# A change to a kernel

A Trainium2 kernel in raw Bass. Each change is traced through the code before it is run; then its result is given, and at the end why.

## The inputs

The reference program's inputs, by name, type and shape:

~~~text
x: float32 [50000, 96]
src: int32 [50000]
dst: int32 [50000]
edge_attr_32: float32 [50000, 32]
L0_gnn_W: float32 [96, 96]
L0_gnn_b: float32 [96]
L1_gnn_W1_msg: float32 [96, 96]
L1_gnn_W1_edge: float32 [32, 96]
L1_gnn_W1_root: float32 [96, 96]
L1_gnn_b1: float32 [96]
L1_gnn_W2_msg: float32 [96, 96]
L1_gnn_W2_edge: float32 [32, 96]
L1_gnn_W2_root: float32 [96, 96]
L1_gnn_b2: float32 [96]
L2_gnn_W: float32 [96, 96]
L2_gnn_b: float32 [96]
L3_gnn_W: float32 [96, 96]
L3_gnn_att_src: float32 [96]
L3_gnn_att_dst: float32 [96]
L3_gnn_bias: float32 [96]
~~~

## The kernel

This version passes the check below. Parts that the changes do not touch are left out, as marked.

~~~python
import numpy as np
import concourse.bass as bass
from concourse import mybir
from contextlib import ExitStack
F32 = mybir.dt.float32
I32 = mybir.dt.int32
F16 = mybir.dt.float16
ALU = mybir.AluOpType
ACT = mybir.ActivationFunctionType
D = 96
DE = 32
Q = 8
# ... lines 13 to 17 left out
NCH = K // Q
# ... lines 19 to 36 left out
    def sem(self, name):
        self.sems.append(self.enter_context(self.nc.semaphore(name)))
        return self.sems[-1]
# ... lines 40 to 49 left out
def clear(sp, sems):
# ... lines 51 to 53 left out
    for first, last in zip(firsts, lasts):
        sp.sem_clear(range(first, last + 1))
def turn(pe, psum, tile_of, n, ident):
    for q in range(n):
        last = pe.transpose(psum[0:D, q * 128:(q + 1) * 128], tile_of(q), ident[:, :])
    return last
# ... lines 60 to 71 left out
def norm_stats(dve, tile_of, n, st, mv, u, done):
# ... lines 73 to 75 left out
    for q in range(n):
        last = dve.bn_aggr(mv[:, u, q, :], st[:, q, :])
    last.then_inc(done, 1)
# ... lines 79 to 81 left out
def norm_apply(act, tile_of, out_of, rstd, shift, u, n):
    for q in range(n):
        last = act.activation(out_of(q), tile_of(q), ACT.Identity, bias=shift[:, u, q:q + 1],
                              scale=rstd[:, u, q:q + 1])
    return last
def segment_kernel(nc, x, x_t, src_k, dst_ext, dst_before, starts, edge_k, W0, b0, W1m, W1e, W1r, b1, W2m, W2e, W2r, b2,
                   Wg, bg, Wa, att, ba, out):
    ctx = ExitStack()
    with ctx:
        def sb(name, shape, dt=F32):
            return ctx.enter_context(nc.sbuf_tensor(name, shape, dt))
        def sem(name):
            return ctx.enter_context(nc.semaphore(name))
# ... lines 95 to 103 left out
        k.sem = sem
        first, second, third, fourth, fifth = (ctx.enter_context(Stage(nc)) for _ in range(5))
        k.ident = sb("ident", [128, 128])
        k.before = sb("before", [128, 128])
# ... lines 108 to 118 left out
        k.lastok = sb("lastok", [128, K])
# ... lines 120 to 123 left out
        k.through = sb("through", [D, 128])
# ... lines 125 to 129 left out
        numbering(nc, k, first, src_k, dst_ext)
        k.O = sb("O", [128, K + 1, D])
        entry(nc, k, first, x, x_t, dst_before, starts, y0, W0, b0)
        layer0(nc, k, second, first, y0, h0, t1, r1, W1m, W1r, b1)
        first.close()
# ... lines 135 to 142 left out
def numbering(nc, k, stage, src_k, dst_ext):
    EXACT = 3
    ctx = ExitStack()
    with ctx:
        def sb(name, shape, dt=F32):
            return ctx.enter_context(nc.sbuf_tensor("nu_" + name, shape, dt))
        def ps(name):
            return ctx.enter_context(nc.psum_tensor("nu_" + name, [128, 512], F32))
        def sem(name):
            return stage.sem("nu_" + name)
        dcur = sb("dcur", [128, K], I32)
        dnext = sb("dnext", [128, K], I32)
        last = sb("last", [128, K])
# ... lines 156 to 188 left out
        E = sb("E", [128, 2, K])
# ... lines 190 to 234 left out
        def _(dve):
# ... lines 236 to 242 left out
            dve.tensor_scalar(last[:, :], k.next_same[:, :], -1.0, 1.0, ALU.mult, ALU.add)
            dve.drain()
            dve.tensor_tensor_scan(upto[:, :], last[:, :], last[:, :], 0.0, ALU.add, ALU.max)\
               .then_inc(totals, 1)
            dve.drain()
            dve.tensor_tensor(lasts[:, :], upto[:, :], last[:, :], ALU.subtract)
            dve.tensor_copy(lasti[:, :], last[:, :])
# ... lines 250 to 258 left out
            dve.scalar_tensor_tensor(hi[:, :], hi[:, :], 1.0, last[:, :], ALU.add, ALU.mult)
# ... lines 260 to 345 left out
        def _(act):
# ... lines 347 to 356 left out
            act.activation(W[:, 0, K:2 * K], psW1[:, 0:K], ACT.Copy).then_inc(taken, 1)
# ... lines 358 to 379 left out
def entry(nc, k, stage, x, x_t, dst_before, starts, y0, W0, b0):
    RING = 8
    HOT = 4
    NHOT = K // HOT
    ctx = ExitStack()
    with ctx:
        def sb(name, shape, dt=F32):
            return ctx.enter_context(nc.sbuf_tensor("en_" + name, shape, dt))
        def ps(name, banks=1):
            return ctx.enter_context(nc.psum_tensor("en_" + name, [128, banks * 512], F32))
        def sem(name):
            return stage.sem("en_" + name)
# ... lines 392 to 404 left out
        after = sb("after", [128, 128])
# ... lines 406 to 424 left out
        factors = sem("factors")
# ... lines 426 to 467 left out
        def _(dve):
# ... lines 469 to 510 left out
            dve.tensor_tensor(k.lastok[:, :], t[:, 0:K], k.dead[:, :], ALU.subtract)
# ... lines 512 to 555 left out
            dve.reciprocal(inv_out[:, :], inv_out[:, :]).then_inc(factors, 1)
# ... lines 557 to 560 left out
            dve.scalar_tensor_tensor(row[:, :], psA[:, 0:K], 256.0, row[:, :], ALU.mult, ALU.add)\
               .then_inc(factors, 1)
# ... lines 563 to 579 left out
        def _(act):
# ... lines 581 to 591 left out
            act.activation(row[:, :], psB[:, 0:K], ACT.Copy).then_inc(copied_b, 1)
            act.wait_ge(factors, 2)
            for c in range(NCH):
# ... lines 595 to 597 left out
                act.activation(y[:, u, :, ROW], row[:, c * Q:(c + 1) * Q], ACT.Copy)
                act.wait_ge(multiplied, 2 * c + 1)
                for q in range(4):
                    made = act.activation(y[:, u, q, 0:D], psY[0][:, q * 128:q * 128 + D], ACT.Copy,
                                          scale=inv_out[:, c * Q + q:c * Q + q + 1])
                made.then_inc(scaled[0], 1)
        @block.tensor
        def _(pe):
# ... lines 606 to 612 left out
            for c in range(NHOT + 1):
                pe.wait_ge(hot_ready, NHOT + c + 1)
                for q in range(HOT if c < NHOT else 1):
                    first, final = c + q == 0, c == NHOT
                    pe.matmul(psA[:, 0:K], hot_hi[:, c % 2, 0, q, :], hot_lo[:, c % 2, q, :],
                              start=first, stop=final)
                    done = pe.matmul(psB[:, 0:K], hot_hi[:, c % 2, 1, q, :], hot_lo[:, c % 2, q, :],
                                     start=first, stop=final)
# ... lines 621 to 633 left out
def layer0(nc, k, stage, old, y0, hist, t1, r1, Wm, Wr, b):
    SLOTS = 4
    HALF = Q // 2
    ctx = ExitStack()
    with ctx:
        def sb(name, shape, dt=F32):
            return ctx.enter_context(nc.sbuf_tensor("l0_" + name, shape, dt))
        def ps(name, banks):
            return ctx.enter_context(nc.psum_tensor("l0_" + name, [128, banks * 512], F32))
        def sem(name):
            return stage.sem("l0_" + name)
        w = sb("w", [D + 1, 2 * D])
        G = sb("G", [128, SLOTS, Q, YW])
        F = sb("F", [128, 1, YW])
# ... lines 648 to 656 left out
        P = psP[:, :].rearrange("p (q d) -> p q d", q=Q)
        weights = sem("weights")
        gathered = [k.sem(f"l0_gathered{s}") for s in range(SLOTS)]
        kept = [sem(f"kept{s}") for s in range(SLOTS)]
        headed = k.sem("l0_headed")
        ready = sem("ready")
        chained = sem("chained")
# ... lines 664 to 677 left out
        LAST = NCH + 4
        block = ctx.enter_context(nc.Block())
        @block.sync
        def _(sp):
# ... lines 682 to 685 left out
            for t in range(LAST + 1):
                if t < NCH:
                    sp.wait_ge(chained, t + 1)
                    sp.dma_start(rows(hist, t), tile(t)).then_inc(kept[t % SLOTS], 16)
# ... lines 690 to 700 left out
        def _(pool):
            for c in range(NCH):
                s = c % SLOTS
                if c >= SLOTS:
                    pool.wait_ge(joined, c - SLOTS + 1)
                    pool.wait_ge(kept[s], 16 * (c // SLOTS))
# ... lines 707 to 711 left out
            for s in range(SLOTS):
                pool.wait_ge(kept[s], 16 * rounds(NCH, s, SLOTS))
# ... lines 714 to 716 left out
        def _(dve):
            dve.memset(w[D:D + 1, 0:D], 0.0)
            dve.memset(xT[D:D + 1, :], 1.0).then_inc(ready, 1)
            def chain(c):
# ... lines 721 to 732 left out
                done.then_inc(chained, 1)
            def close():
                dve.wait_ge(carried, 1)
                dve.wait_ge(headed, 16)
                dve.tensor_tensor(F[:, 0, 0:ROW], F[:, 0, 0:ROW], psF[:, 0:ROW], ALU.add).then_inc(chained, 1)
            def join(c):
                u, n = c % 2, tiles(c)
                dve.wait_ge(counted, c + 1)
                dve.reciprocal(inv[:, u, 0:n], inv[:, u, 0:n])
                dve.drain()
                if c < NCH:
                    dve.tensor_tensor(inv[:, u, :], inv[:, u, :], k.lastok[:, cols(c)], ALU.mult)
                    dve.drain()
                for q in range(n):
                    at = c * Q + q
                    last = dve.scalar_tensor_tensor(k.O[:, at, :], tile(c)[:, q, 0:D], inv[:, u, q:q + 1],
                                                    k.O[:, at, :], ALU.mult, ALU.add)
                last.then_inc(joined, 1)
                dve.drain()
                norm_stats(dve, lambda q: k.O[:, c * Q + q, :], n, st, mv, u, measured)
            def factors(c):
                u, n = c % 2, tiles(c)
                dve.wait_ge(rooted, c + 1)
                dve.reciprocal(rstd[:, u, 0:n], rstd[:, u, 0:n])
                dve.drain()
                norm_shift(dve, mv, rstd, shift, u, n, factored)
# ... lines 759 to 765 left out
            for t in range(LAST + 1):
# ... lines 767 to 770 left out
                if 2 <= t < NCH + 3:
                    factors(t - 2)
                if 1 <= t < NCH + 2:
                    join(t - 1)
# ... lines 775 to 777 left out
        def _(act):
            def count(c):
                act.wait_ge(chained, c + 1)
                act.activation(inv[:, c % 2, 0:tiles(c)], tile(c)[:, :, COUNT], ACT.Sqrt).then_inc(counted, 1)
            def root(c):
                u, n = c % 2, tiles(c)
                act.wait_ge(measured, c + 1)
                act.activation(rstd[:, u, 0:n], mv[:, u, 0:n, 1], ACT.Sqrt, bias=k.eps[:, :]).then_inc(rooted, 1)
            def apply(c):
                act.wait_ge(factored, c + 1)
                own = lambda q: k.O[:, c * Q + q, :]
                norm_apply(act, own, own, rstd, shift, c % 2, tiles(c)).then_inc(normed, 1)
            def copy(c):
# ... lines 791 to 793 left out
                act.activation(xT[0:D, 0:tiles(c) * 128], psT[0:D, 0:tiles(c) * 128], ACT.Copy).then_inc(copied, 1)
            def take(c):
# ... lines 796 to 799 left out
                act.activation(t_out[:, u, 0:n, :], P[:, 0:n, 0:D], ACT.Copy)
                act.activation(r_out[:, u, 0:n, :], P[:, 0:n, D:2 * D], ACT.Copy).then_inc(taken_lo, 1)
            act.wait_ge(ready, 1)
            for t in range(LAST + 1):
                if 2 <= t < NCH + 3:
                    root(t - 2)
# ... lines 806 to 809 left out
                if 2 <= t < NCH + 3:
                    apply(t - 2)
# ... lines 812 to 814 left out
        def _(pe):
            pe.wait_ge(ready, 1)
            pe.wait_ge(weights, 48)
            def turn_rows(c):
                pe.wait_ge(normed, c + 1)
                if c >= 1:
                    pe.wait_ge(copied, c)
                turn(pe, psT, lambda q: k.O[:, c * Q + q, :], tiles(c), k.ident).then_inc(turned, 1)
            def multiply(c):
                pe.wait_ge(copied, c + 1)
                if c >= 1:
                    pe.wait_ge(taken_lo, c)
                    pe.wait_ge(taken_hi, c)
                for q in range(tiles(c)):
                    last = pe.matmul(P[:, q, 0:2 * D], xT[:, q * 128:(q + 1) * 128], w[:, :], start=True, stop=True)
                last.then_inc(multiplied, 1)
            for t in range(LAST + 1):
                if t == NCH:
                    pe.wait_ge(chained, NCH)
                    pe.matmul(psF[:, 0:ROW], k.carry_from[:, :], tile(NCH - 1)[:, Q - 1, 0:ROW],
                              start=True, stop=True).then_inc(carried, 1)
                if 3 <= t < NCH + 4:
                    multiply(t - 3)
                if 2 <= t < NCH + 3:
                    turn_rows(t - 2)
def layer1(nc, k, stage, old, name, table, root_rows, hist, edge_k, We, to, node):
    first = name == "a"
    SLOTS = 4
    HELD = 3
    ctx = ExitStack()
    with ctx:
        def sb(tag, shape, dt=F32):
            return ctx.enter_context(nc.sbuf_tensor(f"l1{name}_{tag}", shape, dt))
        def ps(tag, banks):
            return ctx.enter_context(nc.psum_tensor(f"l1{name}_{tag}", [128, banks * 512], F32))
        def sem(tag):
            return stage.sem(f"l1{name}_{tag}")
        we = sb("we", [DE, D])
        G = sb("G", [128, SLOTS, Q, D])
        F = sb("F", [128, 1, D])
        R = sb("R", [128, HELD, Q, D])
        edge = sb("edge", [DE, 2, Q // 2 * 128])
        chain_in = sb("chain_in", [D, 128])
        chain_out = sb("chain_out", [D, 129])
        if first:
            w = sb("w", [D + 1, 2 * D])
            xT = sb("xT", [D + 1, Q * 128])
            t_out = sb("t_out", [128, 2, Q, D])
            r_out = sb("r_out", [128, 2, Q, D])
            psT, psP = ps("psT", 2), ps("psP", 4)
            P = psP[:, :].rearrange("p (q d) -> p q d", q=Q)
        else:
            st = sb("st", [128, Q, 6])
            mv = sb("mv", [128, 2, Q, 2])
            lg = sb("lg", [128, 2, Q])
            rstd = sb("rstd", [128, 2, Q])
            shift = sb("shift", [128, 2, Q])
            m = sb("m", [128, Q, D])
            t_out = sb("t_out", [128, 2, Q, 2 * D])
        WAYS = 1 if first else 2
        psE = [ps(f"psE{u}", 2) for u in range(WAYS)]
        E = [half[:, :].rearrange("p (q d) -> p q d", q=Q) for half in psE]
        weights = sem("weights")
        ready = sem("ready")
        gathered = [k.sem(f"l1{name}_gathered{s}") for s in range(SLOTS)]
        kept = [sem(f"kept{s}") for s in range(SLOTS)]
        edge_in = [sem(f"edge_in{u}") for u in range(2)]
        rows_in = [sem(f"rows_in{s}") for s in range(HELD)]
        headed = k.sem(f"l1{name}_headed")
        edged = sem("edged")
        if first:
            added = sem("added")
        chained = sem("chained")
        ends_turned = sem("ends_turned")
        ends_chained = sem("ends_chained")
        carried = sem("carried")
        joined = sem("joined")
        stored = [sem(f"stored{u}") for u in range(2)]
        if first:
            turned, copied, multiplied = sem("turned"), sem("copied"), sem("multiplied")
# ... lines 895 to 903 stand in the diff
            clear(sp, old.sems)
            sp.dma_start(we[:, :], We).then_inc(weights, 16)
            if first:
                Wm, Wr, b = node
                sp.dma_start(w[0:D, 0:D], Wm).then_inc(weights, 16)
                sp.dma_start(w[0:D, D:2 * D], Wr).then_inc(weights, 16)
                sp.dma_start(w[D:D + 1, D:2 * D], b).then_inc(weights, 16)
            def load(c):
                if c < NCH:
                    for h in range(2):
                        if c >= 1:
                            sp.wait_ge(edged, 2 * (c - 1) + h + 1)
                        sp.dma_start(edge[:, h, :], edge_k[c][:, h * 512:(h + 1) * 512]).then_inc(edge_in[h], 16)
                if c >= HELD:
                    sp.wait_ge(turned if first else joined, c - HELD + 1)
                sp.dma_start(R[:, c % HELD, 0:tiles(c), :], rows(root_rows, c)).then_inc(rows_in[c % HELD], 16)
            def store(c):
                u, n = c % 2, tiles(c)
                if first:
                    sp.wait_ge(taken_t, c + 1)
                    sp.dma_start(rows(to[0], c), t_out[:, u, 0:n, :]).then_inc(stored[u], 16)
                    sp.wait_ge(taken_r, c + 1)
                    sp.dma_start(rows(to[1], c), r_out[:, u, 0:n, :]).then_inc(stored[u], 16)
                else:
                    sp.wait_ge(weighted, c + 1)
                    sp.dma_start(rows(to[0], c), t_out[:, u, 0:n, :]).then_inc(stored[u], 16)
            load(0)
            for t in range(LAST + 1):
                if t + 1 <= NCH:
                    load(t + 1)
# ... lines 934 to 941 stand in the diff
        def _(pool):
            for c in range(NCH):
                s = c % SLOTS
                if c >= SLOTS:
                    pool.wait_ge(joined, c - SLOTS + 1)
                    pool.wait_ge(kept[s], 16 * (c // SLOTS))
                for q in range(Q):
                    at = c * Q + q
                    pool.indirect_dma_start(G[:, s, q, :], None, table,
                                            bass.IndirectOffsetOnAxis(k.src[:, at:at + 1], 0))\
                        .then_inc(gathered[s], 16)
            for s in range(SLOTS):
                pool.wait_ge(kept[s], 16 * rounds(NCH, s, SLOTS))
            pool.indirect_dma_start(F[:, 0, :], None, hist, bass.IndirectOffsetOnAxis(k.hrow[:, 0:1], 0))\
                .then_inc(headed, 16)
        @block.vector
        def _(dve):
            if first:
                dve.memset(w[D:D + 1, 0:D], 0.0)
                dve.memset(xT[D:D + 1, :], 1.0)
            dve.memset(chain_out[:, 0:1], 0.0).then_inc(ready, 1)
            def chain(c):
                S = tile(c)
                V = S if first else E[c % WAYS][:, :, 0:D]
                if first:
                    dve.wait_ge(gathered[c % SLOTS], 128 * (c // SLOTS + 1))
                dve.wait_ge(edged, 2 * c + 2)
                if first:
                    dve.tensor_tensor(S, S, E[0][:, :, 0:D], ALU.add).then_inc(added, 1)
                    dve.drain()
                else:
                    if c == 0:
                        dve.tensor_copy(S[:, 0, :], V[:, 0, :])
                    dve.drain()
                for q in range(Q):
                    at = c * Q + q
                    if at:
                        before = S[:, q - 1, :] if q else tile(c - 1)[:, Q - 1, :]
                        done = dve.scalar_tensor_tensor(S[:, q, :], before, k.restart[:, at:at + 1], V[:, q, :],
                                                        ALU.add, ALU.max)
                        if q < Q - 1:
                            dve.drain()
                done.then_inc(chained, 1)
            def close():
                dve.wait_ge(ends_turned, 1)
                dve.tensor_copy(chain_in[:, :], psE[0][0:D, 0:128])
                dve.drain()
                dve.tensor_tensor_scan(chain_out[:, 1:129], k.through[:, :], chain_in[:, :], 0.0, ALU.add, ALU.max)\
                   .then_inc(ends_chained, 1)
                dve.wait_ge(carried, 1)
                dve.wait_ge(headed, 16)
                dve.scalar_tensor_tensor(F[:, 0, :], psE[0][:, 512:512 + D], k.no_carry[:, 0:1], F[:, 0, :],
                                         ALU.add, ALU.max)
                dve.drain()
            def join(c):
# ... lines 997 to 1003 stand in the diff
                                                        R[:, s, q, :], ALU.mult, ALU.add)
                else:
                    last = dve.tensor_tensor(r, F[:, :, :], r, ALU.add)
                dve.drain()
                if first:
                    dve.scalar_tensor_tensor(r, r, LEAK, r, ALU.mult, ALU.max).then_inc(joined, 1)
                else:
                    dve.scalar_tensor_tensor(r, r, LEAK, r, ALU.mult, ALU.max)
                    dve.drain()
                    dve.tensor_tensor(k.O[:, cols(c), :], k.O[:, cols(c), :], r, ALU.add).then_inc(joined, 1)
                    dve.drain()
                    norm_stats(dve, lambda q: k.O[:, c * Q + q, :], n, st, mv, c % 2, measured)
            def factors(c):
                dve.wait_ge(rooted, c + 1)
                norm_shift(dve, mv, rstd, shift, c % 2, tiles(c), factored)
            def weigh(c):
                u, n = c % 2, tiles(c)
                dve.wait_ge(exped, c + 1)
# ... lines 1022 to 1034 stand in the diff
        @block.scalar
        def _(act):
            if not first:
                act.preload_act_table_set("natural_log_exp_and_others")
            act.wait_ge(ready, 1)
            def copy(c):
                act.wait_ge(turned, c + 1)
                if c >= 1:
                    act.wait_ge(multiplied, c)
                act.activation(xT[0:D, 0:tiles(c) * 128], psT[0:D, 0:tiles(c) * 128], ACT.Copy).then_inc(copied, 1)
            def take(c):
                u, n = c % 2, tiles(c)
                act.wait_ge(multiplied, c + 1)
                if c >= 2:
# ... lines 1049 to 1054 stand in the diff
                act.activation(lg[:, u, 0:n], mv[:, u, 0:n, 1], ACT.Ln, bias=k.eps[:, :])
                act.drain()
                act.activation(rstd[:, u, 0:n], lg[:, u, 0:n], ACT.Exp, scale=-0.5).then_inc(rooted, 1)
            def apply(c):
                u, n = c % 2, tiles(c)
                act.wait_ge(factored, c + 1)
                own = lambda q: k.O[:, c * Q + q, :]
                norm_apply(act, own, own, rstd, shift, u, n).then_inc(normed, 1)
                act.drain()
                if c >= 1:
                    act.wait_ge(weighted, c)
                act.activation(m[:, 0:n, :], k.O[:, cols(c), :], ACT.Relu).then_inc(relued, 1)
                act.drain()
                if c >= 2:
                    act.wait_ge(stored[u], 16 * (c // 2))
                act.activation(t_out[:, u, 0:n, 0:D], m[:, 0:n, :], ACT.Exp, bias=k.msg_eps[:, :]).then_inc(exped, 1)
            for t in range(LAST + 1):
                if first:
                    if t >= 3:
# ... lines 1074 to 1082 stand in the diff
            pe.wait_ge(ready, 1)
            def edges(c):
                u, s = c % WAYS, c % SLOTS
                if first:
                    if c >= 1:
                        pe.wait_ge(added, c)
                else:
                    if c >= WAYS:
                        pe.wait_ge(chained, c - WAYS + 1)
                    pe.wait_ge(gathered[s], 128 * (c // SLOTS + 1))
                for h in range(2):
                    half = slice(h * Q // 2, (h + 1) * Q // 2)
                    if not first:
                        pe.matmul(E[u][:, half, 0:D], k.ident[:, :], G[:, s, half, :], start=True, stop=False,
                                  skip_group_check=True)
                    pe.wait_ge(edge_in[h], 16 * (c + 1))
                    for i in range(Q // 2):
                        last = pe.matmul(E[u][:, h * Q // 2 + i, 0:D], edge[:, h, i * 128:(i + 1) * 128], we[:, :],
                                         start=first, stop=True, skip_group_check=not first)
                    last.then_inc(edged, 1)
            def close():
                pe.wait_ge(chained, NCH)
                pe.transpose(psE[0][0:D, 0:128], tile(NCH - 1)[:, Q - 1, :], k.ident[:, :]).then_inc(ends_turned, 1)
                pe.wait_ge(ends_chained, 1)
                pe.transpose(psE[0][:, 512:512 + D], chain_out[:, 0:128], k.ident[0:D, 0:D]).then_inc(carried, 1)
            def turn_rows(c):
                pe.wait_ge(joined, c + 1)
                if c >= 1:
                    pe.wait_ge(copied, c)
                turn(pe, psT, lambda q: R[:, c % HELD, q, :], tiles(c), k.ident).then_inc(turned, 1)
            def multiply(c):
                pe.wait_ge(copied, c + 1)
                if c >= 1:
                    pe.wait_ge(taken_r, c)
                for q in range(tiles(c)):
                    last = pe.matmul(P[:, q, 0:2 * D], xT[:, q * 128:(q + 1) * 128], w[:, :], start=True, stop=True)
                last.then_inc(multiplied, 1)
            edges(0)
            for t in range(LAST + 1):
                if t + 1 < NCH:
                    edges(t + 1)
                if t == NCH:
                    close()
                if first and 2 <= t < NCH + 3:
                    multiply(t - 2)
                if first and 1 <= t < NCH + 2:
                    turn_rows(t - 1)
def layer2(nc, k, stage, old, table, hist, t4, Wg, bg, Wa, att, ba):
    SLOTS = 3
    W2 = 2 * D
    ctx = ExitStack()
    with ctx:
        def sb(name, shape, dt=F32):
            return ctx.enter_context(nc.sbuf_tensor("l2_" + name, shape, dt))
        def ps(name, banks):
            return ctx.enter_context(nc.psum_tensor("l2_" + name, [128, banks * 512], F32))
        def sem(name):
            return stage.sem("l2_" + name)
        wg = sb("wg", [D + 1, D])
        w4 = sb("w4", [D + 1, D + 2])
        waT = sb("waT", [D, D])
        att_in = sb("att_in", [D, 2])
        G = sb("G", [128, SLOTS, Q, W2])
        F = sb("F", [128, 1, W2])
        inv = sb("inv", [128, 2, Q, D])
        vT = sb("vT", [D + 1, Q * 128])
        xT = sb("xT", [D + 1, Q * 128])
        st = sb("st", [128, Q, 6])
        mv = sb("mv", [128, 2, Q, 2])
        lg = sb("lg", [128, 2, Q])
        rstd = sb("rstd", [128, 2, Q])
        shift = sb("shift", [128, 2, Q])
        t_out = sb("t_out", [128, 2, Q, D + 2])
        carry = sb("carry", [128, W2])
        psT, psX, psN, psP = ps("psT", 2), ps("psX", 2), ps("psN", 2), ps("psP", 2)
        N = psN[:, :].rearrange("p (q d) -> p q d", q=Q)
        W4 = D + 2
        PACK = 5
        P0 = psP[:, 0:PACK * W4].rearrange("p (q d) -> p q d", q=PACK)
        P1 = psP[:, 512:512 + (Q - PACK) * W4].rearrange("p (q d) -> p q d", q=Q - PACK)
# ... lines 1163 to 1170 left out
        kept = [sem(f"kept{s}") for s in range(SLOTS)]
        headed = k.sem("l2_headed")
        chained = sem("chained")
# ... lines 1174 to 1192 left out
        LAST = NCH + 6
        block = ctx.enter_context(nc.Block())
        @block.sync
        def _(sp):
# ... lines 1197 to 1203 left out
            for t in range(LAST + 1):
                if t < NCH:
                    sp.wait_ge(chained, t + 1)
                    sp.dma_start(rows(hist, t), tile(t)).then_inc(kept[t % SLOTS], 16)
# ... lines 1208 to 1215 left out
        def _(pool):
            for c in range(NCH):
                s = c % SLOTS
                if c >= SLOTS:
                    pool.wait_ge(joined, c - SLOTS + 1)
                    pool.wait_ge(kept[s], 16 * (c // SLOTS))
# ... lines 1222 to 1226 left out
            for s in range(SLOTS):
                pool.wait_ge(kept[s], 16 * rounds(NCH, s, SLOTS))
# ... lines 1229 to 1231 left out
        def _(dve):
# ... lines 1233 to 1239 left out
            def chain(c):
# ... lines 1241 to 1251 left out
                done.then_inc(chained, 1)
            def close():
# ... lines 1254 to 1257 left out
                dve.tensor_tensor(F[:, 0, :], F[:, 0, :], carry[:, :], ALU.add).then_inc(chained, 1)
            def join(c):
                u, n = c % 2, tiles(c)
                v = inv[:, u, 0:n, :]
                dve.wait_ge(inverted, c + 1)
                dve.tensor_tensor(v, v, tile(c)[:, :, D:W2], ALU.mult)
                dve.drain()
                if c < NCH:
                    for q in range(n):
                        at = c * Q + q
                        last = dve.scalar_tensor_tensor(inv[:, u, q, :], inv[:, u, q, :], k.lastok[:, at:at + 1],
                                                        k.O[:, at, :], ALU.mult, ALU.add)
                else:
                    last = dve.tensor_tensor(v, v, k.O[:, cols(c), :], ALU.add)
                last.then_inc(joined, 1)
# ... lines 1273 to 1278 left out
            def factors(c):
                dve.wait_ge(rooted, c + 1)
                norm_shift(dve, mv, rstd, shift, c % 2, tiles(c), factored)
# ... lines 1282 to 1284 left out
            for t in range(LAST + 1):
                if 4 <= t < NCH + 5:
                    factors(t - 4)
# ... lines 1288 to 1291 left out
                if 1 <= t < NCH + 2:
                    join(t - 1)
# ... lines 1294 to 1298 left out
        def _(act):
            def invert(c):
                u, n = c % 2, tiles(c)
                v = inv[:, u, 0:n, :]
                act.wait_ge(chained, c + 1)
# ... lines 1304 to 1307 left out
                act.activation(v, v, ACT.Exp, scale=-1.0).then_inc(inverted, 1)
            def copy_v(c):
# ... lines 1310 to 1312 left out
                act.activation(vT[0:D, 0:tiles(c) * 128], psT[0:D, 0:tiles(c) * 128], ACT.Copy).then_inc(copied_v, 1)
            def root(c):
                u, n = c % 2, tiles(c)
                act.wait_ge(measured, c + 1)
                act.activation(lg[:, u, 0:n], mv[:, u, 0:n, 1], ACT.Ln, bias=k.eps[:, :])
                act.drain()
                act.activation(rstd[:, u, 0:n], lg[:, u, 0:n], ACT.Exp, scale=-0.5).then_inc(rooted, 1)
            def apply(c):
                act.wait_ge(factored, c + 1)
                own = lambda q: k.O[:, c * Q + q, :]
                norm_apply(act, own, own, rstd, shift, c % 2, tiles(c)).then_inc(normed, 1)
            def copy_x(c):
# ... lines 1325 to 1327 left out
                act.activation(xT[0:D, 0:tiles(c) * 128], psX[0:D, 0:tiles(c) * 128], ACT.Copy).then_inc(copied_x, 1)
            def take(c):
# ... lines 1330 to 1334 left out
                for a, z, P in parts(n):
                    last = act.activation(t_out[:, u, a:z, :], P[:, 0:z - a, :], ACT.Copy)
                last.then_inc(taken, 1)
            act.preload_act_table_set("natural_log_exp_and_others")
            act.wait_ge(ready, 2)
            for t in range(LAST + 1):
# ... lines 1341 to 1346 left out
                if 4 <= t < NCH + 5:
                    apply(t - 4)
                if 3 <= t < NCH + 4:
                    root(t - 3)
# ... lines 1351 to 1353 left out
        def _(pe):
# ... lines 1355 to 1365 left out
            def mix(c):
# ... lines 1367 to 1369 left out
                for q in range(tiles(c)):
                    last = pe.matmul(N[:, q, 0:D], vT[:, q * 128:(q + 1) * 128], wg[:, :], start=True, stop=True)
                last.then_inc(mixed, 1)
# ... lines 1373 to 1377 left out
            def multiply(c):
# ... lines 1379 to 1381 left out
                for a, z, P in parts(tiles(c)):
                    for q in range(a, z):
                        last = pe.matmul(P[:, q - a, :], xT[:, q * 128:(q + 1) * 128], w4[:, :],
                                         start=True, stop=True)
                last.then_inc(multiplied, 1)
            for t in range(LAST + 1):
                if t == NCH:
                    pe.wait_ge(chained, NCH)
# ... lines 1390 to 1401 left out
def layer3(nc, k, stage, t4, hist, out):
    SLOTS = 4
# ... lines 1404 to 1406 left out
    with ctx:
        def sb(name, shape, dt=F32):
            return ctx.enter_context(nc.sbuf_tensor("l3_" + name, shape, dt))
        def ps(name):
            return ctx.enter_context(nc.psum_tensor("l3_" + name, [128, 512], F32))
        def sem(name):
            return stage.sem("l3_" + name)
        G = sb("G", [128, SLOTS, Q, YW])
        F = sb("F", [128, 1, YW])
        H = sb("H", [128, 2, Q, YW])
# ... lines 1417 to 1429 left out
        masked = sb("masked", [128, 128])
# ... lines 1431 to 1441 left out
        kept = [sem(f"kept{s}") for s in range(SLOTS)]
# ... lines 1443 to 1449 left out
        chained = sem("chained")
# ... lines 1451 to 1467 left out
        LAST = NCH + 5
        block = ctx.enter_context(nc.Block())
        @block.sync
        def _(sp):
            for t in range(NCH + 2):
# ... lines 1473 to 1477 left out
                if 0 <= c < NCH:
                    sp.wait_ge(chained, c + 1)
                    sp.dma_start(rows(hist, c), tile(c)).then_inc(kept[c % SLOTS], 16)
        @block.gpsimd
        def _(pool):
            def gather(c):
                s = c % SLOTS
                if c >= SLOTS:
                    pool.wait_ge(joined, c - SLOTS + 1)
                    pool.wait_ge(kept[s], 16 * (c // SLOTS))
# ... lines 1488 to 1492 left out
            def head():
                for s in range(SLOTS):
                    pool.wait_ge(kept[s], 16 * rounds(NCH, s, SLOTS))
# ... lines 1496 to 1505 left out
            for t in range(LAST + 1):
# ... lines 1507 to 1515 left out
        def _(dve):
# ... lines 1517 to 1520 left out
            dve.tensor_tensor(to_score[:, :], k.own[:, 0:K, 1], k.lastok[:, :], ALU.mult)
            dve.tensor_scalar(not_last[:, :], k.lastok[:, :], -1.0, BIG, ALU.add, ALU.mult)
            dve.tensor_scalar(masked[:, :], k.carry_into[:, :], -1.0, BIG, ALU.add, ALU.mult)
# ... lines 1524 to 1560 left out
            def chain(c):
# ... lines 1562 to 1569 left out
                done.then_inc(chained, 1)
            def close_score():
                dve.tensor_scalar(diag[:, :], k.ident[:, :], top[:, K:K + 1], None, ALU.mult).then_inc(diagonal, 1)
                dve.wait_ge(spread_top, 1)
                dve.tensor_tensor(X[:, :], psR[:, 128:256], masked[:, :], ALU.add)
# ... lines 1575 to 1587 left out
            def close():
# ... lines 1589 to 1591 left out
                dve.scalar_tensor_tensor(F[:, 0, 0:W3], F[:, 0, 0:W3], diag[:, 0:1], psF[:, 0:W3],
                                         ALU.mult, ALU.add).then_inc(chained, 1)
                dve.drain()
            def weigh(c):
                u, n = c % 2, tiles(c)
                dve.wait_ge(exped, c + 1)
                dve.tensor_tensor(total[:, 0:n], tile(c)[:, :, SCORE], ex[:, u, 2, 0:n], ALU.mult)
                dve.drain()
                dve.tensor_tensor(total[:, 0:n], total[:, 0:n], ex[:, u, 3, 0:n], ALU.add)
                dve.drain()
                dve.reciprocal(total[:, 0:n], total[:, 0:n])
                dve.drain()
                dve.tensor_tensor(share[:, u, :, 0:n], ex[:, u, 2:4, 0:n],
                                  total[:, 0:n].unsqueeze(1).to_broadcast([128, 2, n]), ALU.mult)\
                   .then_inc(weighed, 1)
            def join(c):
                u, n = c % 2, tiles(c)
                dve.wait_ge(mixed, c + 1)
                for q in range(n):
                    last = dve.scalar_tensor_tensor(e_out[:, c % 3, q, :], tile(c)[:, q, 0:D], share[:, u, 0, q:q + 1],
                                                    e_out[:, c % 3, q, :], ALU.mult, ALU.add)
                last.then_inc(joined, 1)
# ... lines 1614 to 1619 left out
            def factors(c):
                u, n = c % 2, tiles(c)
                dve.wait_ge(rooted, c + 1)
                dve.reciprocal(rstd[:, u, 0:n], rstd[:, u, 0:n])
                dve.drain()
                norm_shift(dve, mv, rstd, shift, u, n, factored)
            for t in range(LAST + 1):
                if t < NCH:
                    score(t)
                if 4 <= t < NCH + 5:
                    factors(t - 4)
                if 1 <= t < NCH + 1:
                    chain(t - 1)
                    weigh(t - 1)
                if t == NCH:
                    close_score()
                if t == NCH + 1:
                    close()
                    weigh(NCH)
                if 3 <= t < NCH + 4:
                    measure(t - 3)
                if 2 <= t < NCH + 3:
                    join(t - 2)
        @block.scalar
        def _(act):
            def exps(c):
# ... lines 1646 to 1651 left out
                for q in range(Q):
                    last = act.activation(tile(c)[:, q, 0:W3], tile(c)[:, q, 0:W3], ACT.Copy,
                                          scale=ex[:, u, 1, q:q + 1])
                last.then_inc(scaled, 1)
# ... lines 1656 to 1663 left out
            def mix(c):
# ... lines 1665 to 1669 left out
                for q in range(n):
                    last = act.activation(e_out[:, c % 3, q, :], H[:, u, q, 0:D], ACT.Copy, scale=share[:, u, 1, q:q + 1])
                last.then_inc(mixed, 1)
# ... lines 1673 to 1676 left out
            def root(c):
                u, n = c % 2, tiles(c)
                act.wait_ge(measured, c + 1)
                act.activation(rstd[:, u, 0:n], mv[:, u, 0:n, 1], ACT.Sqrt, bias=k.eps[:, :]).then_inc(rooted, 1)
            def apply(c):
                u, n = c % 2, tiles(c)
                act.wait_ge(factored, c + 1)
                norm_apply(act, lambda q: e_out[:, c % 3, q, :], lambda q: k.O[:, c * Q + q, :], rstd, shift, u, n)\
                    .then_inc(normed, 1)
            for t in range(LAST + 1):
# ... lines 1687 to 1694 left out
                if 4 <= t < NCH + 5:
                    apply(t - 4)
                if 3 <= t < NCH + 4:
                    root(t - 3)
        @block.tensor
        def _(pe):
# ... lines 1701 to 1707 left out
            pe.wait_ge(chained, NCH)
# ... lines 1709 to 1741 left out
~~~

## The check

Each version is built for the chip and then run in the instruction-level simulator with its race detector on. The run must end, and the outputs must be finite and agree with the reference within bounds. A version can fail by a data race, a semaphore race, a deadlock, NaN or inf, wrong values, a read of memory that it has not written, or a refusal by the build. The simulator fills memory that was never written with NaN and refuses most reads of bytes that still belong to an earlier tile. The race detector takes semaphore waits and drains, with what follows from them, as order. Queue order serves between TensorE's matmuls and transposes, except in the row-tile case below; on another engine it does not order a compute instruction's write after an earlier compute instruction's read, whatever the distance. It also counts as data races, when nothing orders them, two engines on one PSUM bank and 32-partition quadrant, reads included; two matmuls from different row tiles of one tiling mode into one bank and quadrant; and two Pool instructions in which different Q7 cores both read or both write the same 16 partitions, the cores being counted from each operand's start partition. A wait on an engine's compute instruction covers its earlier compute instructions. Most reads of SBUF or PSUM bytes last written under another tensor's name are refused, padding included.

## Change 1, to the kernel above

~~~diff
--- before.py
+++ after.py
@@ -895,9 +895,11 @@
             taken_t, taken_r = sem("taken_t"), sem("taken_r")
         else:
             measured, rooted, factored, normed = sem("measured"), sem("rooted"), sem("factored"), sem("normed")
+            masked = sem("masked")
             relued, exped, weighted = sem("relued"), sem("exped"), sem("weighted")
         tile = lambda c: G[:, c % SLOTS, :, :] if c < NCH else F[:, :, :]
-        LAST = NCH + 3
+        LAG = 1 if first else 2
+        LAST = NCH + LAG + 2
         block = ctx.enter_context(nc.Block())
         @block.sync
         def _(sp):
@@ -934,8 +936,8 @@
                 if t < NCH:
                     sp.wait_ge(chained, t + 1)
                     sp.dma_start(rows(hist, t), tile(t)).then_inc(kept[t % SLOTS], 16)
-                if t >= 3:
-                    store(t - 3)
+                if t >= LAG + 2:
+                    store(t - LAG - 2)
             for u in range(2):
                 sp.wait_ge(stored[u], (32 if first else 16) * rounds(NCH + 1, u, 2))
         @block.gpsimd
@@ -997,7 +999,10 @@
                 n, s = tiles(c), c % HELD
                 r = R[:, s, 0:n, :]
                 dve.wait_ge(rows_in[s], 16 * (c // HELD + 1))
-                if c < NCH:
+                if not first and c < NCH:
+                    dve.wait_ge(masked, c + 1)
+                    dve.tensor_tensor(r, tile(c), r, ALU.add)
+                elif c < NCH:
                     for q in range(n):
                         at = c * Q + q
                         last = dve.scalar_tensor_tensor(R[:, s, q, :], tile(c)[:, q, :], k.lastok[:, at:at + 1],
@@ -1022,13 +1027,15 @@
                 dve.scalar_tensor_tensor(t_out[:, u, 0:n, D:2 * D], m[:, 0:n, :], MSG_EPS, t_out[:, u, 0:n, 0:D],
                                          ALU.add, ALU.mult).then_inc(weighted, 1)
             for t in range(LAST + 1):
+                if not first and 2 <= t < NCH + 3:
+                    join(t - 2)
+                if not first and 3 <= t < NCH + 4:
+                    factors(t - 3)
                 if t < NCH:
                     chain(t)
-                if not first and 2 <= t < NCH + 3:
-                    factors(t - 2)
-                if not first and t >= 3:
-                    weigh(t - 3)
-                if 1 <= t < NCH + 2:
+                if not first and t >= 4:
+                    weigh(t - 4)
+                if first and 1 <= t < NCH + 2:
                     join(t - 1)
                 if t == NCH:
                     close()
@@ -1049,6 +1056,16 @@
                     act.wait_ge(stored[u], 32 * (c // 2))
                 act.activation(t_out[:, u, 0:n, :], P[:, 0:n, 0:D], ACT.Copy).then_inc(taken_t, 1)
                 act.activation(r_out[:, u, 0:n, :], P[:, 0:n, D:2 * D], ACT.Copy).then_inc(taken_r, 1)
+            def mask(c):
+                s = c % SLOTS
+                act.wait_ge(chained, min(c + 2, NCH))
+                act.wait_ge(kept[s], 16 * (c // SLOTS + 1))
+                if c == NCH - 1:
+                    act.wait_ge(ends_turned, 1)
+                for q in range(Q):
+                    at = c * Q + q
+                    last = act.activation(tile(c)[:, q, :], tile(c)[:, q, :], ACT.Copy, scale=k.lastok[:, at:at + 1])
+                last.then_inc(masked, 1)
             def root(c):
                 u, n = c % 2, tiles(c)
                 act.wait_ge(measured, c + 1)
@@ -1074,9 +1091,12 @@
                         take(t - 3)
                     if 2 <= t < NCH + 3:
                         copy(t - 2)
-                elif 2 <= t < NCH + 3:
-                    root(t - 2)
-                    apply(t - 2)
+                else:
+                    if 3 <= t < NCH + 4:
+                        root(t - 3)
+                        apply(t - 3)
+                    if 1 <= t < NCH + 1:
+                        mask(t - 1)
         @block.tensor
         def _(pe):
             pe.wait_ge(weights, 64 if first else 16)
~~~

### Trace

1. The hunks, in order.
 - Semaphores: `masked` is added for layer b only. `LAG` is 1 for a and 2 for b, so `LAST` is NCH+3 (unchanged) for a and NCH+4 for b.
 - SP: `store` runs at `t >= LAG + 2` on chunk `t - LAG - 2`.
 - DVE join, b with c < NCH: waits `masked >= c+1`, then adds whole tiles, `r = tile(c) + r`. It touches G and R.
 - DVE loop, b: join(t-2), factors(t-3), chain(t), weigh(t-4), close at NCH. Layer a: chain, join(t-1), close.
 - ACT: new `mask(c)` scales G slot c%4 in place by `k.lastok`, with waits on `chained`, `kept[s]` and `ends_turned`.
 - ACT loop, b: root and apply of t-3, then mask(t-1).

2. Layer a: is anything altered? `store(t - 3)` at t >= 3 is the old line. `elif c < NCH` is reached with `first` true, so the per-q loop runs as before. join(t-1) still follows chain(t) and precedes close. `masked` is named only inside `mask` and under `not first`, neither of which runs for a. Layer a is unchanged.

3. Trip coverage for b. join: t=2..NCH+2 gives c=0..NCH. factors, root and apply: t=3..NCH+3 gives 0..NCH. weigh and store: t=4..NCH+4 gives 0..NCH. mask: t=1..NCH gives 0..NCH-1. `LAST` = NCH+4 reaches the last of these. join(NCH) reads F at t=NCH+2, after close at t=NCH, which ends in a drain.

4. Who else touches tile(c) when mask(c) writes it?
 - PE `edges(c)` reads G[:, s] as the moving operand. chain(c) waits `edged >= 2c+2` and mask waits on chain, so those reads are over.
 - chain(c) writes it; chain(c+1) reads `tile(c)[:, Q-1]`. `act.wait_ge(chained, min(c + 2, NCH))` covers both: for c=0 the value is 2, after chain(1); for c=5 it is 7, after chain(6).
 - c=NCH-1 has no later chain, but PE close transposes `tile(NCH-1)[:, Q-1, :]`. That increments `ends_turned`, on which mask waits.
 - The history DMA reads tile(c). For c=5, s=1, mask waits `kept[1] >= 32`, which is the second full store on that slot (c=1, then c=5).
 All four readers are closed by printed waits.

5. Can `kept[s]` reach that value from the wrong increment? The slot's DMAs are c, c+4, and so on. The DMA for c+4 needs chained c+5, hence the gather of c+4, whose pool wait is `kept[s] >= 16*((c+4)//4)`, i.e. chunk c's full count, and `joined >= c+1`. Thus at most one store per slot is in flight, and the full multiple of 16 is the value that the Trainium skill's DMA page accepts as landed data. The next increment also needs join(c), hence mask(c), so mask's wait cannot be passed by it.

6. Reuse of the slot after mask. gather(c+4) waits `joined >= c+1`; join(c) waited for `masked >= c+1`, attached to the last of mask's eight activations, and a wait covers earlier ones on that engine. The `joined` increment is on the k.O addition, which follows the read of tile(c) on DVE. ACT's writes and DVE's read both precede the gather.

7. Does history keep unmasked values, as the final head gather needs? mask waits for the store, so hist holds the chained rows. The carry between partitions uses the transpose taken before the last mask. The next chunk's chain already read column Q-1 unmasked. The old formula was `tile*lastok + R`; the new one is `(tile*lastok) + R`. The result agrees up to rounding.

8. Operand legality. r is [128, 8, 96] and tile(c) is `G[:, s, :, :]` = [128, 8, 96]; both are fp32 in SBUF from partition 0. ACT Copy with a [128,1] scale and an in-place [128,96] tile takes the forms that the ScalarE page describes, and Copy sits in every table set as filler, so the preloaded set holds it. `k.lastok` is written in `entry`, several blocks earlier, under its own name. What orders blocks is not printed in detail, but `clear(sp, old.sems)` at the start of a block already demands that the old stage be over on all engines.

9. Deadlock: middle trip t=10. DVE join(8) needs mask(8), which is ACT t=9, needing chained 10 (chain(9), DVE t=9) and the store of 8 (SP t=8). ACT t=9 first runs root and apply of 6: root(6) needs join(6) (DVE t=8); apply(6) needs factors(6) (DVE t=9) and weighted 6, which is weigh(5) at DVE t=9. weigh(5) follows chain(9), and chain(9) needs edges(9): gather(9) wants joined 6 (join(5), DVE t=7), and the edge DMA comes from load(9) at SP t=8. apply(6) also needs stored[0] >= 48, i.e. store(4), SP t=8. That store needs weigh(4), DVE t=8. Every arrow goes to an earlier trip or an earlier line of the same trip.

10. SP's own order. load(11) at t=10 waits `joined >= 9`, join(8), at the head of DVE t=10. Its chain back, by step 9, needs SP only up to trip 8. PE edges(11) waits chained 10 and load(11)'s edge DMA, which SP issues before that joined wait. No cycle arises. First trips: load(3) at SP t=2 waits joined 1, join(0), DVE t=2; mask(0) at ACT t=1 waits chained 2, chain(1) at DVE t=1, and the store of 0 at SP t=0. It closes.

11. The end. DVE t=NCH: join(NCH-2) needs mask(NCH-2), where the min gives chained NCH, already met. weigh(NCH-4) needs apply at ACT t=NCH-1. close needs PE's two transposes and `headed`. headed needs all `kept`, the last issued at SP t=NCH-1 after load(NCH), which waits joined NCH-2, i.e. join(NCH-3) at DVE t=NCH-1. mask(NCH-1) at ACT t=NCH follows apply(NCH-3), whose factors(NCH-3) and weigh(NCH-4) both precede close on DVE. It closes.

12. Small buffers under the new order. join(c) rewrites mv[u] at t=c+2; factors(c-2) at t=c+1 waited for root(c-2), and norm_shift's own read is followed by join's drains. shift[u] is rewritten in factors(c) after `rooted >= c+1`, and root(c) follows apply(c-2) on ACT. rstd and lg are rewritten after drains inside apply, and norm_shift's read of rstd lies behind `factored`. st is rewritten after three drains. m and t_out keep their `weighted` and `stored` waits. R slot c%3 is reloaded only after join(c).

13. chain(t) now follows factors directly. Its `dve.drain()` after the edged wait orders the read of `tile(c-1)[:, Q-1]` after chain(t-1)'s write. chain(t) writes slot t%4, while ACT may be masking slot (t-1)%4 or (t-2)%4. mask(t-1) waits for chain(t), so chain(t)'s read is safe.

14. No fault is found. The riskiest access is mask's in-place write of the tile that the next chain, the history DMA and the closing transpose still read; the `chained`, `kept[s]` and `ends_turned` waits at the head of `mask` close it. The residue is in omitted lines such as `norm_shift` and the semaphore budget, where one more semaphore is a small addition. The forecast is a pass.

Verdict before the run: it passes the check (chance of passing: 90 in 100).

### Result

The version passed the check. It also gave the right result on a Trainium2 chip.

## Why change 1 passed

A near version failed with a data race:

~~~text
RaceCondition: Single-core race (core 0)
WRITE(l1b_G) without proper synchronization with prior op READ(l1b_G) which is PE instruction #4425, but this WRITE is only synchronized with PE instructions through #4424.
Prior Instruction I-26036 :  PE Matmult wait:S[l1b_chained]>=49 out=[dt.float32@l1b_psE0_set:[[1024, 96], [1, 128]]] in=[dt.float32@ident_set:[[128, 128], [1, 128]], dt.float32@l1b_G_set+672:[[3072, 128], [1, 96]]] start_tensor_calc=True stop_tensor_calc=True is_transpose=True tile_size=(128, 128) tile_position=(0, 0)  update:S[l1b_ends_turned]++1
[cut]
~~~

From that version to this one:

~~~diff
--- before.py
+++ after.py
@@ -1061,4 +1061,6 @@
                 act.wait_ge(chained, min(c + 2, NCH))
                 act.wait_ge(kept[s], 16 * (c // SLOTS + 1))
+                if c == NCH - 1:
+                    act.wait_ge(ends_turned, 1)
                 for q in range(Q):
                     at = c * Q + q
~~~

The riskiest access is `mask(c)`, where ACT scales G in place. Besides `chain(c)` itself, the readers of that tile that this write must follow are `edges(c)`, the next chain, the history DMA and, for the last chunk, the closing transpose. The waits on `chained` and `kept[s]` cover the first three.

They do not cover the last. For c = NCH-1, `min(c + 2, NCH)` is NCH, and PE's `close` waits for that same value before it transposes `tile(NCH - 1)[:, Q - 1, :]`. One `chained` increment therefore releases both the reader and the writer.

The near version's message shows this. The prior read is the transpose that waits `l1b_chained>=49`, so NCH is 49. It reads `l1b_G_set+672`, which is slot 48 % 4 = 0 and row group 7 (7 × 96). It is PE instruction #4425, and the write is synchronized only through #4424. The message does not print the writer, which is likely the `q` = 7 activation of `mask(48)`.

The added `act.wait_ge(ends_turned, 1)` waits on the increment attached to that transpose. The deciding rule, from the check and the message, is that a write needs a semaphore wait that covers another engine's earlier read.

No cycle follows. The transpose needs `chained` at 49, and `chain(48)` stands in DVE's trip 48, before `join(47)` and `join(48)`.

The trace in hindsight. Step 4 decided it: it named the transpose as one of the four readers and `ends_turned` as its wait. Steps 9 to 11 recount correctly and exclude a deadlock.

Step 13 is false in "ACT may be masking slot (t-1)%4 or (t-2)%4". While `chain(t)` runs, `mask(t-1)` still waits for `chained` at t+1 (at NCH when t is NCH-1), and `join(t-2)`, earlier in the same DVE trip, has already waited for `mask(t-2)`. Neither slot can be under the mask then. The conclusion of that step stands.

Step 8 inferred the order between blocks from `clear(sp, old.sems)`, and step 12 rested on the unprinted `norm_shift`. The pass settles both for the simulator. The correct chip result agrees with them.

To carry over. When an in-place write is added to a tile of a ring, list every reader of that tile, including one that serves only the last chunk. Check that the writer waits on an increment attached to each read by another engine or a DMA, to a later compute instruction of the same engine if the read is a compute instruction's, or to later work behind a wait or drain that covers that read, not on the same increment that releases the reader; for a read by the writer's own engine, an explicit drain between the two serves too.
